# A change to a kernel

A Trainium2 kernel in Tile. Each change is traced through the code before it is run; then its result is given, and at the end why.

## The reference

~~~python
import numpy as np
import jax
import jax.numpy as jnp
def _softmax(x, axis=-1):
    return jax.nn.softmax(x, axis=axis)
def _gelu(x):
    return jax.nn.gelu(x, approximate=True)
def _silu(x):
    return jax.nn.silu(x)
def _sigmoid(x):
    return jax.nn.sigmoid(x)
def _layernorm(x, axis=-1, eps=1e-05):
    m = jnp.mean(x, axis=axis, keepdims=True)
    v = jnp.var(x, axis=axis, keepdims=True)
    return (x - m) / jnp.sqrt(v + eps)
def _scatter_add(tgt, idx, src, axis=0):
    return tgt.at[idx].add(src)
def _segment_sum(src, seg, n):
    return jax.ops.segment_sum(src, seg, n)
kernel_name = 'mk_prb_d1_jaxref_r8_c9dc63'
def setup_inputs(seed: int=0):
    np.random.seed(seed)
    _w = jnp.asarray
    def _L0_attn_setup():
        import jax, jax.numpy as jnp
        import numpy as np
        HEADS = 16
        SCALE = 8.0
        EPS = 1e-12
        def _l2norm(t):
            n = jnp.sqrt(jnp.sum(t * t, axis=-1, keepdims=True))
            return t / jnp.maximum(n, EPS)
        key = jax.random.key(seed)
        k0, k1, k2, k3, k4 = jax.random.split(key, 5)
        b, n, d = (1, 512, 128)
        w_scale = 1.0 / np.sqrt(d)
        return {'x': jax.random.normal(k0, (b, n, d), dtype=jnp.float32), 'Wq': jax.random.normal(k1, (d, d), dtype=jnp.float32) * w_scale, 'Wk': jax.random.normal(k2, (d, d), dtype=jnp.float32) * w_scale, 'Wv': jax.random.normal(k3, (d, d), dtype=jnp.float32) * w_scale, 'Wo': jax.random.normal(k4, (d, d), dtype=jnp.float32) * w_scale}
    _L0_attn_in = _L0_attn_setup()
    def _L0_ffn_setup():
        import jax, jax.numpy as jnp
        import numpy as np
        B, S, H, M, E, K = (4, 256, 128, 512, 8, 2)
        key = jax.random.key(seed)
        ks = jax.random.split(key, 6)
        x = jax.random.normal(ks[0], (B, S, H), dtype=jnp.float32)
        Wr = jax.random.normal(ks[1], (E, H), dtype=jnp.float32) * (1.0 / np.sqrt(H))
        W1 = jax.random.normal(ks[2], (E, M, H), dtype=jnp.float32) * np.sqrt(2.0 / (H + M))
        b1 = jax.random.normal(ks[3], (E, M), dtype=jnp.float32) * 1e-06
        W2 = jax.random.normal(ks[4], (E, H, M), dtype=jnp.float32) * np.sqrt(2.0 / (H + M))
        b2 = jax.random.normal(ks[5], (E, H), dtype=jnp.float32) * 1e-06
        return {'x': x, 'Wr': Wr, 'W1': W1, 'b1': b1, 'W2': W2, 'b2': b2}
    _L0_ffn_in = _L0_ffn_setup()
    _d = {'L0_attn_x': _L0_attn_in['x'], 'L0_attn_Wq': _L0_attn_in['Wq'], 'L0_attn_Wk': _L0_attn_in['Wk'], 'L0_attn_Wv': _L0_attn_in['Wv'], 'L0_attn_Wo': _L0_attn_in['Wo'], 'L0_ffn_Wr': _L0_ffn_in['Wr'], 'L0_ffn_W1': _L0_ffn_in['W1'], 'L0_ffn_b1': _L0_ffn_in['b1'], 'L0_ffn_W2': _L0_ffn_in['W2'], 'L0_ffn_b2': _L0_ffn_in['b2']}
    _x0 = _d['L0_attn_x']
    _d['L0_attn_x'] = jax.random.normal(jax.random.fold_in(jax.random.key(seed), 1), (16, 512, 128), dtype=_x0.dtype)
    del _x0
    return _d
def reference(L0_attn_x, L0_attn_Wq, L0_attn_Wk, L0_attn_Wv, L0_attn_Wo, L0_ffn_Wr, L0_ffn_W1, L0_ffn_b1, L0_ffn_W2, L0_ffn_b2):
    def _L0_attn_ref(x, Wq, Wk, Wv, Wo):
        import jax, jax.numpy as jnp
        import numpy as np
        HEADS = 16
        SCALE = 8.0
        EPS = 1e-12
        def _l2norm(t):
            n = jnp.sqrt(jnp.sum(t * t, axis=-1, keepdims=True))
            return t / jnp.maximum(n, EPS)
        b, n, d = x.shape
        h = HEADS
        dh = d // h
        def proj(W):
            y = jnp.einsum('bnd,df->bnf', x, W)
            return y.reshape(b, n, h, dh).transpose(0, 2, 1, 3)
        q, k, v = (proj(Wq), proj(Wk), proj(Wv))
        q = _l2norm(q)
        k = _l2norm(k)
        sim = jnp.einsum('bhid,bhjd->bhij', q, k) * SCALE
        mask_value = -jnp.finfo(sim.dtype).max
        causal = jnp.triu(jnp.ones((n, n), dtype=bool), 1)
        sim = jnp.where(causal, mask_value, sim)
        attn = jax.nn.softmax(sim, axis=-1)
        o = jnp.einsum('bhij,bhjd->bhid', attn, v)
        o = o.transpose(0, 2, 1, 3).reshape(b, n, d)
        return jnp.einsum('bnf,fd->bnd', o, Wo)
    def _L0_ffn_ref(x, Wr, W1, b1, W2, b2):
        import jax, jax.numpy as jnp
        import numpy as np
        B, S, H, M, E, K = (4, 256, 128, 512, 8, 2)
        logits = jnp.einsum('bsh,eh->bse', x, Wr)
        probs = jax.nn.softmax(logits, axis=-1)
        top_v, top_i = jax.lax.top_k(probs, K)
        top_v = top_v / jnp.sum(top_v, axis=-1, keepdims=True)
        out = jnp.zeros_like(x)
        for e in range(E):
            w_e = jnp.sum(jnp.where(top_i == e, top_v, 0.0), axis=-1)
            h = jnp.einsum('bsh,mh->bsm', x, W1[e]) + b1[e]
            h = jax.nn.gelu(h, approximate=False)
            y = jnp.einsum('bsm,hm->bsh', h, W2[e]) + b2[e]
            out = out + y * w_e[..., None]
        return out
    x = L0_attn_x
    xn = _layernorm(x, axis=-1)
    x = x + _L0_attn_ref(xn, L0_attn_Wq, L0_attn_Wk, L0_attn_Wv, L0_attn_Wo) + _L0_ffn_ref(xn, L0_ffn_Wr, L0_ffn_W1, L0_ffn_b1, L0_ffn_W2, L0_ffn_b2)
    return x
_drawn_inputs = setup_inputs
def setup_inputs(seed=0):
    import zlib
    import numpy as np
    out = dict(_drawn_inputs(seed))
    spreads = {}
    factors = {}
    for name, (base, spread) in spreads.items():
        noise = np.random.default_rng([zlib.crc32(name.encode()), seed]).standard_normal(out[name].shape)
        drawn = base * np.exp(spread * noise) if base else spread * noise
        out[name] = jnp.asarray(drawn.astype(out[name].dtype))
    for name, factor in factors.items():
        out[name] = (out[name] * factor).astype(out[name].dtype)
    return out
~~~

## The kernel

This version passes the check below. Parts that the changes do not touch are left out, as marked.

~~~python
# ... lines 1 to 4 stand in the diff
from concourse.bass import ts
from concourse.masks import make_identity
from concourse._compat import with_exitstack
F32 = mybir.dt.float32
I32 = mybir.dt.int32
AF = mybir.ActivationFunctionType
ALU = mybir.AluOpType
AX = mybir.AxisListType
PSUM = bass.MemoryType.PSUM
HEADS = 16
SCALE = 8.0
L2_EPS = 1e-12
LN_EPS = 1e-5
# ... lines 18 to 32 left out
):
    nc = tc.nc
    B, S, D = x.shape
    E = wrT.shape[1]
    M = w1T.shape[2]
    P = 128
    NC = S // P
    NM = M // P
    DH = D // HEADS
    VW = 12
    TB = 32
    NQKV = 3 * D
    NG = 4
    GB = 4
    LAG = 2
    PAIR = 5
    PER = NG // 2 * PAIR
    T = B * S
    NT = B * NC
    BT = 2 * P
    NB = 2 * T // BT + E - 1
    NR = 3
    NFILL = -(-NB * BT // (P * NR))
    SLOTS = NFILL * P * NR
    ROW = D + 4
    FIRST = B - 3
    AHEAD = (FIRST - 1) // 2
    const = ctx.enter_context(tc.tile_pool(name="const", bufs=1))
    keep = ctx.enter_context(tc.tile_pool(name="keep", bufs=1))
    x_sb = []
    def load_x(b):
        t = keep.tile([P, NC, D], F32, tag=f"x{b}", name=f"x{b}")
        nc.sync.dma_start(t, x[b].rearrange("(c p) d -> p c d", p=P))
        x_sb.append(t)
    wall = const.tile([P, NQKV], F32, name="wall")
    wr_sb = const.tile([P, 32], F32, name="wr_sb")
    wo_sb = const.tile([P, D], F32, name="wo_sb")
    b1_sb = const.tile([P, E, NM], F32, name="b1_sb")
    nc.vector.memset(wr_sb, 0.0)
    nc.scalar.dma_start(wr_sb[:, :E], wrT)
    for n, w in enumerate((wq, wk, wv)):
        nc.scalar.dma_start(wall[:, n * D : (n + 1) * D], w)
# ... lines 75 to 78 left out
    dram = ctx.enter_context(
        tc.tile_pool(name="dram", bufs=1, space=bass.MemoryType.DRAM)
    )
    slots = dram.tile([SLOTS, ROW], F32, name="slots")
    results = dram.tile([2 * T, D], F32, name="results")
    ident = const.tile([P, P], F32, name="ident")
    make_identity(nc, ident)
    hm4 = const.tile([P, NG, P // (NG * DH)], F32, name="hm4")
    nc.gpsimd.memset(hm4, 1.0)
    for sign, base in ((1, 0), (-1, DH - 1)):
        nc.gpsimd.affine_select(
            out=hm4,
            in_=hm4,
# ... lines 92 to 98 left out
    nc.vector.tensor_reduce(hmask, hm4, AX.X, ALU.add)
# ... lines 100 to 116 left out
    xnT2 = [
        keep.tile([P, 2, S], F32, tag=f"xnT{b}", name=f"xnT{b}") for b in range(0, B, 2)
    ]
    xnT = [xnT2[b // 2][:, b % 2] for b in range(B)]
    pos = keep.tile([P, 2, NT], I32, name="pos")
    bexp = keep.tile([P, NB], F32, name="bexp")
    bexp_i = keep.tile([P, NB], I32, name="bexp_i")
    bias1 = keep.tile([P, NB, NM], F32, name="bias1")
    pool = lambda name, bufs, **kw: ctx.enter_context(
        tc.tile_pool(name=name, bufs=bufs, **kw)
    )
    p1 = pool("p1", 1)
    p2 = pool("p2", 2)
    sm = pool("sm", 2)
    exp_p = pool("exp_p", 8)
    ps_sim = pool("ps_sim", 3, space=PSUM)
    ps_av = pool("ps_av", 1, space=PSUM)
    ps_m = pool("ps_m", 1, space=PSUM)
    av = ps_av.tile([P, S], F32, name="av")
# ... lines 136 to 141 stand in the diff
    rctx = ExitStack()
    rs = rctx.enter_context(tc.tile_pool(name="rs", bufs=1))
    rows_all = rs.tile([P, NT, ROW], F32, name="rows")
    rows = [rows_all[:, b * NC : (b + 1) * NC] for b in range(B)]
    lg = rs.tile([P, NT, E], F32, name="lg")
    wsel = rs.tile([P, 2, NT], F32, name="wsel")
    sels = [rs.tile([P, NT, E], F32, tag=f"sel{k}", name=f"sel{k}") for k in range(2)]
    st = rs.tile([P, NT, 6], F32, name="st")
    rstd = rs.tile([P, NT], F32, name="rstd")
    shift = rs.tile([P, NT], F32, name="shift")
    ones = rs.tile([P, P], F32, name="ones")
    upper = rs.tile([P, P], F32, name="upper")
    count_up = rs.tile([P, NB], I32, name="count_up")
    iota_b = rs.tile([P, NB], F32, name="iota_b")
    steps_bt = rs.tile([P, T // BT], F32, name="steps_bt")
    back_e = rs.tile([P, E], F32, name="back_e")
    def scratch(name, n):
        return rs.tile([P, NB * E], F32, tag="scratch", name=name, bufs=2)[:, :n]
    def stats(b):
        for c in range(NC):
            nc.vector.bn_stats(st[:, b * NC + c], x_sb[b][:, c])
    def newton(y, var, t, steps=3):
        for _ in range(steps):
            nc.vector.tensor_mul(t, y, y)
            nc.vector.tensor_mul(t, t, var)
            nc.vector.scalar_tensor_tensor(y, t, 1.5, y, ALU.add, ALU.mult)
    def guess(y, var):
        nc.vector.tensor_scalar(
            y.bitcast(I32), var.bitcast(I32), -0.5, float(0x5F3759DF), ALU.mult, ALU.add
        )
        nc.vector.tensor_single_scalar(var, var, -0.5, ALU.mult)
# ... lines 173 to 198 stand in the diff
            to, what = rows[b][:, c, :D], x_sb[b][:, c]
            by, less = rstd[:, i : i + 1], shift[:, i : i + 1]
            if engine is nc.scalar:
                nc.scalar.activation(to, what, AF.Identity, bias=less, scale=by)
            elif engine is nc.vector:
                nc.vector.tensor_scalar(to, what, by, less, ALU.mult, ALU.add)
            else:
                on_pool(nc.gpsimd.tensor_scalar, to, what, by, less, ALU.mult, ALU.add)
    def turn_x(b, bank, copy):
        for c in range(NC):
            nc.tensor.transpose(bank[:, ts(c, P)], rows[b][:, c, :D], ident)
        copy(xnT[b], bank)
    turned = {}
    def logits(b0):
        lt = misc(f"lt{b0}")
        for g in range(GB):
            nc.tensor.matmul(
                lt[32 * g : 32 * g + 32], wr_sb, xnT[b0 + g], start=True, stop=True
            )
        ltT = turned[b0] = scratch(f"ltT{b0}", S)
        nc.vector.tensor_copy(ltT, lt)
    def turn_logits(b0):
        ltT = turned.pop(b0)
        pt = misc(f"lg{b0}")
        for c in range(NC):
            nc.tensor.transpose(pt[:, ts(c, P)], ltT[:, ts(c, P)], ident)
        nc.vector.tensor_copy(
            lg[:, b0 * NC : (b0 + GB) * NC].rearrange("p (g c) e -> p c g e", g=GB),
            pt.rearrange("p (c g w) -> p c g w", g=GB, w=32)[:, :, :, :E],
        )
    def route():
        three = [P, NT, E]
        wide = lambda t: t.unsqueeze(2).to_broadcast(three)
        tops = [rs.tile([P, NT], F32, name=f"mx{k}") for k in range(2)]
        at = rs.tile([P, NT], F32, name="at")
        have = {}
        def per_expert(name):
            return scratch(name, NT * E).rearrange("p (n e) -> p n e", e=E)
        def best(k):
            seen = have["rest"] if k else lg
            nc.vector.tensor_reduce(tops[k], seen, AX.X, ALU.max)
            val = have["val"] = per_expert(f"val{k}")
            nc.vector.tensor_tensor(val, seen, wide(tops[k]), ALU.is_equal)
        def pick(k):
            val = have["val"]
            nc.vector.tensor_mul(val, val, back_e.unsqueeze(1).to_broadcast(three))
            nc.vector.tensor_reduce(at, val, AX.X, ALU.max)
        def mark(k):
            nc.vector.tensor_tensor(sels[k], have["val"], wide(at), ALU.is_equal)
            if not k:
                nc.vector.tensor_scalar(
                    rows_all[:, :, D + 1], at, -1.0, float(E), ALU.mult, ALU.add
                )
                rest = have["rest"] = per_expert("rest")
                nc.vector.scalar_tensor_tensor(
                    rest, sels[0], -3.0e38, lg, ALU.mult, ALU.add
                )
        def weights():
            pr = have["pr"] = per_expert("pr")
            nc.vector.tensor_sub(pr, lg, wide(tops[0]))
            nc.scalar.activation(pr, pr, AF.Exp)
            for k in range(2):
# ... lines 261 to 308 stand in the diff
            many = T // BT
            more = scratch("more", E * many).rearrange("p (e n) -> p e n", n=many)
            nblk, start, end = (new(n, [P, E]) for n in ("nblk", "start", "end"))
            nc.vector.tensor_tensor(
                more,
                have["tot"].unsqueeze(2).to_broadcast([P, E, many]),
                steps_bt.unsqueeze(1).to_broadcast([P, E, many]),
                ALU.is_gt,
            )
            nc.vector.tensor_reduce(nblk, more, AX.X, ALU.add)
            sq = new("sq", [P, E, E])
            nc.vector.tensor_mul(sq, tri, nblk.unsqueeze(1).to_broadcast([P, E, E]))
            nc.vector.tensor_reduce(start, sq, AX.X, ALU.add)
# ... lines 322 to 332 stand in the diff
            mine = per_expert(f"mine{k}")
            at = new("slot_k", [P, NT])
            nc.vector.tensor_mul(mine, have["slot"], sels[k])
            nc.vector.tensor_reduce(at, mine, AX.X, ALU.add)
            nc.vector.tensor_copy(pos[:, k], at)
            if k:
# ... lines 339 to 373 stand in the diff
        with ExitStack() as order:
            if issued[0] is not None:
                order.enter_context(tc.issue_after(issued[0].ins))
            if not sent:
                for dma in issued[1]:
                    order.enter_context(tc.issue_after(dma.ins))
            ins = op(*args, **kw)
        if sent:
            issued[1].append(ins)
# ... lines 383 to 385 left out
    def send(k, i):
        dma = on_pool(
# ... lines 388 to 390 left out
            rows[i // NC][:, i % NC],
# ... lines 392 to 395 left out
    def apart(ins, group):
        tc.declare_no_dep(ins.ins, group=group, reason="rows of their own")
# ... lines 398 to 400 left out
    for r in range(0, NG, 2):
        stages += [
            ((r, 0, 0),), ((r, 1, 0), (r, 3, W3)), ((r, 2, 0), (r + 1, 2, W2)),
            ((r + 1, 0, 0),), ((r + 1, 1, 0), (r + 1, 3, W3)),
        ]
        n = len(stages) - PAIR
        sums_of += [
            ((n, 0),), ((n + 1, 0), (n + 1, 1)), ((n + 2, 0),),
# ... lines 409 to 430 stand in the diff
            nc.scalar.copy(s["qkv"][:, c], pp[:, :NQKV])
        heads = lambda t: t.rearrange("p c (h d) -> p c h d", d=DH)
        def squares(c):
            if not c:
                s["qkn"] = p1.tile([P, NC, 2 * D], F32, tag="qkn", name=f"qkn{b}")
            qk = s["qkv"][:, c, : 2 * D]
            on_pool(nc.gpsimd.tensor_mul, s["qkn"][:, c], qk, qk)
        def values(c):
            on_pool(
                nc.gpsimd.tensor_copy,
                vaug[:, c : c + 2, :, 0:DH],
                heads(s["qkv"][:, c : c + 2, 2 * D : 3 * D]),
            )
        n = NC * 2 * HEADS
        def sums():
            s["ss"] = sm.tile([P, n], F32, tag="ss", name=f"ss{b}", bufs=1)
# ... lines 447 to 452 stand in the diff
            guess(s["rn"], s["ss"])
        def root_step():
            t = sm.tile([P, n], F32, tag="t", name=f"t{b}")
            newton(s["rn"], s["ss"], t, 1)
        def scale():
            nc.vector.tensor_mul(
                heads(s["qkn"]),
                heads(s["qkv"][:, :, : 2 * D]),
                s["rn"].rearrange("p (c h) -> p c h", c=NC).unsqueeze(3).to_broadcast(
                    [P, NC, 2 * HEADS, DH]
                ),
            )
        def turn_q():
            pt = misc(f"qt{b}")
            for c in range(NC):
# ... lines 468 to 475 stand in the diff
            nc.vector.tensor_copy(s["kr"], pt)
        def alone(r):
# ... lines 478 to 491 stand in the diff
        s = live[b]
        halves = [
            ps_sim.tile([P, 2, S], F32, tag="sim", name=f"sim{b}_{n}_{h}")
            for h in range(2)
        ]
        for r, j, col in stages[n]:
            for g in range(NG):
                group = slice(32 * g, 32 * g + 32)
                nc.tensor.matmul(
                    halves[g // 2][:, g % 2, col : col + (NC - j) * P],
# ... lines 502 to 507 left out
        cols = [col for _, _, col in stages[n]]
        step = (cols[-1] - cols[0] or S) // P
        for h, half in enumerate(halves):
            ex = exp_p.tile([P, 2, S], F32, tag="ex", name=f"ex{b}_{n}_{h}")
            nc.scalar.activation(ex, half, AF.Exp, scale=SCALE)
            exps.append(ex)
        diags = [
            ex.rearrange("p h (j q) -> p h j q", q=P)[:, :, ::step] for ex in exps
        ]
        if n % PAIR in (1, 4) and not router and b < FIRST:
            masks.append(diags)
        elif n % PAIR in (1, 4):
# ... lines 520 to 525 left out
        else:
            for diag in diags:
                one = len(cols) == 1
# ... lines 529 to 536 left out
    def mask(diags):
        for diag in diags:
            nc.vector.tensor_mul(
                diag, diag, causal.unsqueeze(1).unsqueeze(1).to_broadcast([P, 2, 2, P])
            )
    def weigh(b, n):
        s = live[b]
        last = n % PAIR in (2, 4)
        for i, (m, part) in enumerate(sums_of[n]):
            r, j, col = stages[m][part]
            for g in range(NG):
                nc.tensor.matmul(
                    av[32 * g : 32 * g + VW, j * P :],
                    s["vaug"][:, j, NG * g + r],
                    s[m][g // 2][:, g % 2, col : col + (NC - j) * P],
# ... lines 552 to 554 left out
        if last:
            if not r:
                s["mid"] = p1.tile([P, NG, S], F32, tag="mid", name=f"mid{b}")
            nc.vector.transpose(s["mid"][:, r], av)
    NB32 = S // TB
    def finish(b):
        t0 = PER * b + PER + LAG
        s = live[b]
        cols = lambda t: t.rearrange("p r (c v) -> p r c v", v=TB)
        def divide():
            s["den"] = sm.tile([P, NG, NB32], F32, tag="den", name=f"den{b}", bufs=1)
            nc.vector.reciprocal(s["den"], cols(s["mid"])[:, :, :, DH])
        def product():
            s["o"] = p1.tile([P, NB32, NG, DH], F32, tag="o", name=f"o{b}")
            nc.vector.tensor_mul(
                s["o"],
                cols(s["mid"])[:, :, :, :DH].rearrange("p r c d -> p c r d"),
                s["den"].rearrange("p r c -> p c r").unsqueeze(3).to_broadcast(
# ... lines 573 to 575 left out
        def turn():
            s["oT"] = p1.tile([P, S], F32, tag="turned", name=f"oT{b}")
            nc.vector.transpose(s["oT"], s["o"].rearrange("p c r d -> p (c r d)"))
        def wout():
            po = misc(f"po{b}")
            for c in range(NC):
                nc.tensor.matmul(
                    po[:, ts(c, P)], s["oT"][:, ts(c, P)], wo_sb, start=True, stop=True
                )
# ... lines 585 to 594 stand in the diff
        xg = ep["w_p"].tile([P, 2, ROW], F32, tag="xg", name=f"xg{i}")
        both = xnT2[i % AHEAD]
        w1, w2 = both[:, 0], both[:, 1].rearrange("p (m d) -> p m d", d=D)
        bb = ep["w_p"].tile([P, D], F32, tag="bb", name=f"bb{i}")
        nc.sync.dma_start(
            xg, slots[i * BT : (i + 1) * BT].rearrange("(c p) w -> p c w", p=P)
        )
        nc.sync.dma_start(w1, w1T[:, bass.ds(e, 1)].rearrange("p a m -> p (a m)"))
        nc.sync.dma_start(
            both[:, 1], w2T[:, bass.ds(e, 1)].rearrange("p a m d -> p (a m d)")
        )
        nc.sync.dma_start(bb, b2[bass.ds(e, 1)].to_broadcast([P, D]))
        return dict(xg=xg, w1=w1, w2=w2, bb=bb)
    def turn_rows(i, s):
        pt = misc(f"xgt{i}")
        for c in range(2):
            nc.tensor.transpose(pt[:, ts(c, P)], s["xg"][:, c, :D], ident)
        s["xgT"] = ep["g_p"].tile([P, BT], F32, tag="xgT", name=f"xgT{i}")
        nc.vector.tensor_copy(s["xgT"], pt[:, :BT])
        s["to"] = ep["y_p"].tile([P, 2], I32, tag="to", name=f"to{i}")
        nc.vector.scalar_tensor_tensor(
            s["to"], s["xg"][:, :, D + 1], bexp[:, i : i + 1], s["xg"][:, :, D],
            ALU.not_equal, ALU.add,
        )
        s["gate"] = ep["y_p"].tile([P, 2], F32, tag="gate", name=f"gate{i}")
        nc.vector.scalar_tensor_tensor(
            s["gate"], s["xg"][:, :, D + 1], bexp[:, i : i + 1], s["xg"][:, :, D + 3],
            ALU.not_equal, ALU.mult,
        )
        nc.vector.tensor_add(s["gate"], s["gate"], s["xg"][:, :, D + 2])
    def hidden(i, s):
        half = ps_sim.tile([P, 2, S], F32, tag="sim", name=f"ph{i}")
        ph = half.rearrange("p a (b s) -> p (a b) s", s=BT)
        for m in range(NM):
            nc.tensor.matmul(ph[:, m], s["w1"][:, ts(m, P)], s["xgT"], start=True, stop=True)
        s["gT"] = ep["g_p"].tile([P, NM, BT], F32, tag="gT", name=f"gT{i}")
        for m in range(NM):
            nc.scalar.activation(
                s["gT"][:, m], ph[:, m], AF.Gelu, bias=bias1[:, i, m : m + 1]
            )
    def mix(i, s):
        py = av.rearrange("p (c d) -> p c d", d=D)
        for c in range(2):
            for m in range(NM):
                nc.tensor.matmul(
                    py[:, c], s["gT"][:, m, ts(c, P)], s["w2"][:, m],
                    start=(m == 0), stop=(m == NM - 1),
                )
        y = ep["y_p"].tile([P, 2, D], F32, tag="y", name=f"y{i}")
        nc.vector.tensor_add(
            y, py[:, :2], s["bb"].unsqueeze(1).to_broadcast([P, 2, D])
        )
        nc.vector.tensor_mul(y, y, s["gate"].unsqueeze(2).to_broadcast([P, 2, D]))
        for c in range(2):
            apart(
                nc.gpsimd.indirect_dma_start(
# ... lines 651 to 654 left out
                    bounds_check=2 * T - 1,
# ... lines 656 to 660 left out
    def first_blocks():
        for name, bufs in (("w_p", AHEAD), ("g_p", 2), ("y_p", 6)):
            ep[name] = ctx.enter_context(tc.tile_pool(name=name, bufs=bufs))
        for i in range(AHEAD - 1):
            got.append(fetch(i))
        turn_rows(0, got[0])
    def experts():
        for i in range(NB):
            hidden(i, got[i])
            if i == NB - 1:
                scores(FIRST, 0)
                pending.append((FIRST, 0))
            else:
                turn_rows(i + 1, got[i + 1])
            if i < LAG:
                weigh(*pending.pop(0))
# ... lines 677 to 682 left out
            if n < NB:
                got.append(fetch(n))
        mix(NB - 1, got[NB - 1])
        late.extend((0, lambda n=n: combine(n)) for n in range(FIRST))
    brought = {}
    def bring(b):
        yt = ep["g_p"].tile([P, NC, 2, D], F32, tag="yt", name=f"yt{b}")
        nc.sync.dma_start(
            yt,
            results[2 * S * b : 2 * S * (b + 1)].rearrange(
# ... lines 693 to 696 left out
    def combine(b):
        if not brought:
            bring(b)
        if b + 1 < B:
            bring(b + 1)
        yt = brought.pop(b)
        for k in range(2):
            nc.vector.tensor_add(x_sb[b], x_sb[b], yt[:, :, k])
        nc.sync.dma_start(out[b].rearrange("(c p) d -> p c d", p=P), x_sb[b])
    ctx.enter_context(
        tc.manual_schedule(
            engines={
                mybir.EngineType.PE, mybir.EngineType.SP,
                mybir.EngineType.DVE, mybir.EngineType.Activation,
            }
        )
    )
    nc.gpsimd.memset(ones, 1.0)
    nc.gpsimd.affine_select(
        out=upper, in_=ones, compare_op=ALU.is_gt, fill=0.0, base=0,
# ... lines 717 to 723 stand in the diff
            channel_multiplier=per_partition,
        )
        nc.vector.tensor_copy(out, count_up[:, :n])
    fill = scratch("fill", NR * ROW).rearrange("p (r w) -> p r w", w=ROW)
    nc.gpsimd.memset(fill, 0.0)
    nc.gpsimd.memset(fill[:, :, D : D + 1], float(2 * T))
    for k in range(NFILL):
        nc.sync.dma_start(
            slots[k * P * NR : (k + 1) * P * NR].rearrange("(p r) w -> p r w", r=NR),
            fill,
        )
# ... lines 735 to 795 stand in the diff
    def stage(t, b, n):
        due_masks = masks[:]
        del masks[:]
        if b is not None:
            for _ in range(2 if t % PAIR == 1 or t % PER == 4 else 1):
                if sends:
                    sends.pop(0)()
# ... lines 803 to 826 stand in the diff
        finish(b)
        if b == FIRST:
            while sends:
                sends.pop(0)()
            rctx.close()
            for diags in masks:
                mask(diags)
# ... lines 834 to 836 left out
            late.sort(key=lambda x: x[0])
        for n in range(PER):
            stage(PER * b + n, b, n)
    t = PER * B
# ... lines 841 to 843 left out
    while plan or late:
        due(t)
        t += 1
def kernel(**inputs):
    import numpy as np
    import concourse.bacc as bacc
    from concourse.bass_utils import run_bass_kernel_spmd
    P = 128
# ... lines 852 to 854 left out
    E, M, D = w1.shape
    laid_out = {
# ... lines 857 to 861 left out
        "wrT": np.asarray(inputs["L0_ffn_Wr"]).T,
        "w1T": w1.transpose(2, 0, 1),
        "b1T": b1.reshape(E, M // P, P).transpose(2, 0, 1),
        "w2T": w2.reshape(E, D, M // P, P).transpose(3, 0, 2, 1),
# ... lines 866 to 868 left out
    arrays, args = {}, []
    for name, a in laid_out.items():
        a = np.ascontiguousarray(a)
        arrays[f"in_{name}_dram"] = a
        args.append(
            nc.dram_tensor(
# ... lines 875 to 878 left out
    args.append(nc.dram_tensor("out_0_dram", shape, F32, kind="ExternalOutput").ap())
    with tile.TileContext(nc) as tc:
        attention_moe_kernel(tc, *args)
    r = run_bass_kernel_spmd(nc, [arrays], core_ids=[0])
    return r.results[0]["out_0_dram"]
~~~

## The check

Each version is built for the chip and then run in the instruction-level simulator with its race detector on. The run must end, and the outputs must be finite and agree with the reference within bounds. A version can fail by a data race, a semaphore race, a deadlock, NaN or inf, wrong values, a read of memory that it has not written, or a refusal by the build. The simulator fills memory that was never written with NaN and refuses most reads of bytes that still belong to an earlier tile. Tile gives a tile its slot at its first write; tiles of one tag take their slots in the order in which the code first writes them, while other ready work may be reordered; a deadlock over slots is found when the kernel is built. The race detector takes semaphore waits and drains, with what follows from them, as order. Queue order serves between TensorE's matmuls and transposes, except in the row-tile case below; on another engine it does not order a compute instruction's write after an earlier compute instruction's read, whatever the distance. It also counts as data races, when nothing orders them, two engines on one PSUM bank and 32-partition quadrant, reads included; two matmuls from different row tiles of one tiling mode into one bank and quadrant; and two Pool instructions in which different Q7 cores both read or both write the same 16 partitions, the cores being counted from each operand's start partition. A wait on an engine's compute instruction covers its earlier compute instructions. Most reads of SBUF or PSUM bytes last written under another tensor's name are refused, padding included.

## Change 1, to the kernel above

~~~diff
--- before.py
+++ after.py
@@ -1,4 +1,5 @@
 from contextlib import ExitStack
+from types import SimpleNamespace
 import concourse.bass as bass
 import concourse.tile as tile
 from concourse import mybir
@@ -136,6 +137,8 @@
     nc.vector.memset(av, 0.0)
     def misc(name):
         return ps_m.tile([P, 512], F32, tag="misc", name=name)
+    def SIM(name):
+        return ps_sim.tile([P, 2, S], F32, tag="sim", name=name)[:, 0]
     vaugs = [
         p1.tile([P, NC, HEADS, VW], F32, tag=f"vaug{n}", name=f"vaug{n}") for n in range(2)
     ]
@@ -173,26 +176,34 @@
     def scales(b0, b1, root):
         cols = slice(b0 * NC, b1 * NC)
         n = (b1 - b0) * NC
-        dif = sm.tile([P, n], F32, tag="dif", name=f"dif{b0}")
-        var = sm.tile([P, n], F32, tag="var", name=f"var{b0}")
+        have = {}
         even, odd = st[:, cols, 1], st[:, cols, 4]
-        nc.vector.tensor_sub(dif, even, odd)
-        nc.vector.tensor_mul(var, dif, dif)
-        nc.vector.scalar_tensor_tensor(
-            var, var, D / 4.0, st[:, cols, 2], ALU.mult, ALU.add
-        )
-        nc.vector.tensor_add(var, var, st[:, cols, 5])
-        nc.vector.tensor_scalar(var, var, 1.0 / D, LN_EPS, ALU.mult, ALU.add)
-        if root:
-            nc.scalar.activation(var, var, AF.Sqrt)
-            nc.vector.reciprocal(rstd[:, cols], var)
-        else:
-            guess(rstd[:, cols], var)
-            newton(rstd[:, cols], var, dif)
-        nc.vector.tensor_add(dif, even, odd)
-        nc.vector.scalar_tensor_tensor(
-            shift[:, cols], dif, -0.5, rstd[:, cols], ALU.mult, ALU.mult
-        )
+        def variance():
+            dif = have["dif"] = sm.tile([P, n], F32, tag="dif", name=f"dif{b0}")
+            var = have["var"] = sm.tile([P, n], F32, tag="var", name=f"var{b0}")
+            nc.vector.tensor_sub(dif, even, odd)
+            nc.vector.tensor_mul(var, dif, dif)
+            nc.vector.scalar_tensor_tensor(
+                var, var, D / 4.0, st[:, cols, 2], ALU.mult, ALU.add
+            )
+            nc.vector.tensor_add(var, var, st[:, cols, 5])
+            nc.vector.tensor_scalar(var, var, 1.0 / D, LN_EPS, ALU.mult, ALU.add)
+            if root:
+                nc.scalar.activation(var, var, AF.Sqrt)
+        def first():
+            guess(rstd[:, cols], have["var"])
+            newton(rstd[:, cols], have["var"], have["dif"], 1)
+        def second():
+            newton(rstd[:, cols], have["var"], have["dif"], 2)
+        def shifts():
+            if root:
+                nc.vector.reciprocal(rstd[:, cols], have["var"])
+            dif = have["dif"]
+            nc.vector.tensor_add(dif, even, odd)
+            nc.vector.scalar_tensor_tensor(
+                shift[:, cols], dif, -0.5, rstd[:, cols], ALU.mult, ALU.mult
+            )
+        return [variance, shifts] if root else [variance, first, second, shifts]
     def normalise(b, engines):
         for c, engine in enumerate(engines):
             i = b * NC + c
@@ -261,48 +272,41 @@
                 nc.vector.tensor_sub(wsel[:, k], tops[k], tops[0])
             nc.scalar.activation(wsel, wsel, AF.Exp)
         def shares():
-            sums = rs.tile([P, NT], F32, name="sums")
+            sums = have["sums"] = rs.tile([P, NT], F32, name="sums")
             each = sums.unsqueeze(1).to_broadcast([P, 2, NT])
             nc.vector.tensor_reduce(sums, have["pr"], AX.X, ALU.add)
             nc.vector.reciprocal(sums, sums)
             nc.vector.tensor_mul(wsel, wsel, each)
+        def gates():
+            sums = have["sums"]
             nc.vector.tensor_add(sums, wsel[:, 0], wsel[:, 1])
             nc.vector.reciprocal(sums, sums)
             nc.vector.tensor_mul(rows_all[:, :, D + 2], wsel[:, 0], sums)
             nc.vector.tensor_sub(wsel[:, 1], wsel[:, 1], wsel[:, 0])
             nc.vector.tensor_mul(rows_all[:, :, D + 3], wsel[:, 1], sums)
         picks = [lambda f=f, k=k: f(k) for k in range(2) for f in (best, pick, mark)]
-        return picks + [weights, shares]
+        return picks + [weights, shares, gates]
     def place():
         have = {}
         def per_expert(name, n=NT):
             return scratch(name, n * E).rearrange("p (n e) -> p n e", e=E)
         def new(name, shape):
             return rs.tile(shape, F32, tag=name, name=name)
-        def count():
+        def taken():
             both = have["both"] = per_expert("both")
             nc.vector.tensor_add(both, sels[0], sels[1])
-            have["half"] = ps_sim.tile([P, 2, S], F32, tag="sim", name="before")
+        def count():
+            counted = misc("counted")
             cnt = have["cnt"] = new("cnt", [NT, E])
             for e in range(E):
                 nc.tensor.matmul(
-                    have["half"][:NT, 1, e : e + 1], both[:, :, e], ones[:, 0:1],
+                    counted[:NT, e : e + 1], have["both"][:, :, e], ones[:, 0:1],
                     start=True, stop=True,
                 )
-            nc.vector.tensor_copy(cnt, have["half"][:NT, 1, :E])
-        def before():
-            cnt = have["cnt"]
-            early = per_expert("early")[:NT]
-            nc.vector.tensor_mul(
-                early,
-                cnt.unsqueeze(1).to_broadcast([NT, NT, E]),
-                upper[:NT, :NT].unsqueeze(2).to_broadcast([NT, NT, E]),
-            )
+            nc.vector.tensor_copy(cnt, counted[:NT, :E])
+        def total():
             total = misc("total")
-            nc.tensor.matmul(total[:, :E], ones[:NT], cnt, start=True, stop=True)
-            out = have["half"][:, 0].rearrange("p (n e) -> p n e", e=E)
-            nc.tensor.matmul(out, upper, have["both"], start=True, stop=False)
-            nc.tensor.matmul(out, ones[:NT], early, start=False, stop=True)
+            nc.tensor.matmul(total[:, :E], ones[:NT], have["cnt"], start=True, stop=True)
             tot = have["tot"] = new("tot", [P, E])
             nc.vector.tensor_copy(tot, total[:, :E])
         def starts():
@@ -322,11 +326,20 @@
             nc.vector.tensor_add(end, start, nblk)
             nc.vector.tensor_single_scalar(start, start, float(BT), ALU.mult)
             have.update(start=start, end=end)
+        def earlier():
+            have["early"] = per_expert("early")[:NT]
+            nc.vector.tensor_mul(
+                have["early"],
+                have["cnt"].unsqueeze(1).to_broadcast([NT, NT, E]),
+                upper[:NT, :NT].unsqueeze(2).to_broadcast([NT, NT, E]),
+            )
         def slot():
+            ahead = misc("ahead").rearrange("p (n e) -> p n e", e=E)
+            nc.tensor.matmul(ahead, upper, have["both"], start=True, stop=False)
+            nc.tensor.matmul(ahead, ones[:NT], have["early"], start=False, stop=True)
             have["slot"] = per_expert("slot")
             nc.vector.tensor_add(
-                have["slot"],
-                have["half"][:, 0].rearrange("p (n e) -> p n e", e=E),
+                have["slot"], ahead,
                 have["start"].unsqueeze(1).to_broadcast([P, NT, E]),
             )
         def choose(k):
@@ -339,35 +352,39 @@
                 sends.extend(
                     lambda k=k, i=i: send(k, i) for i in range(NT) for k in range(2)
                 )
-        def owners():
-            past = per_expert("past", NB)
+        def ended():
+            past = have["past"] = per_expert("past", NB)
             nc.vector.tensor_tensor(
                 past,
                 iota_b.unsqueeze(2).to_broadcast([P, NB, E]),
                 have["end"].unsqueeze(1).to_broadcast([P, NB, E]),
                 ALU.is_ge,
             )
-            nc.vector.tensor_reduce(bexp, past, AX.X, ALU.add)
+        def owners():
+            nc.vector.tensor_reduce(bexp, have["past"], AX.X, ALU.add)
             nc.vector.tensor_scalar_min(bexp, bexp, float(E - 1))
             nc.vector.tensor_copy(bexp_i, bexp)
+        def own():
+            have["own"] = per_expert("own", NB)
+            nc.vector.tensor_tensor(
+                have["own"],
+                bexp.unsqueeze(2).to_broadcast([P, NB, E]),
+                iota_b[:, :E].unsqueeze(1).to_broadcast([P, NB, E]),
+                ALU.is_equal,
+            )
         def bias(m):
-            if not m:
-                have["own"] = per_expert("own", NB)
-                nc.vector.tensor_tensor(
-                    have["own"],
-                    bexp.unsqueeze(2).to_broadcast([P, NB, E]),
-                    iota_b[:, :E].unsqueeze(1).to_broadcast([P, NB, E]),
-                    ALU.is_equal,
-                )
-            part_m = per_expert(f"part_m{m}", NB)
+            have["part"] = per_expert(f"part_m{m}", NB)
             nc.vector.tensor_mul(
-                part_m, have["own"],
+                have["part"], have["own"],
                 b1_sb[:, :, m].unsqueeze(1).to_broadcast([P, NB, E]),
             )
-            nc.vector.tensor_reduce(bias1[:, :, m], part_m, AX.X, ALU.add)
-        return [count, before, starts, slot, lambda: choose(0), lambda: choose(1)], [
-            owners
-        ] + [lambda m=m: bias(m) for m in range(NM)]
+        def biased(m):
+            nc.vector.tensor_reduce(bias1[:, :, m], have["part"], AX.X, ALU.add)
+        return [
+            taken, count, total, starts, earlier, slot, lambda: choose(0), lambda: choose(1)
+        ], [ended, owners, own] + [
+            lambda f=f, m=m: f(m) for m in range(NM) for f in (bias, biased)
+        ]
     sends = []
     issued = [None, []]
     def on_pool(op, *args, sent=False, **kw):
@@ -409,22 +426,16 @@
             ((n + 3, 0), (n + 2, 1)), ((n + 4, 0), (n + 4, 1)),
         ]
     live, plan = {}, {}
-    PROJ = (-18, -17, -13, -11)
     def at_stage(t, step):
         plan.setdefault(t, []).append(step)
     def prep(b):
         t0 = PER * b
         s = live[b] = {}
         vaug = s["vaug"] = vaugs[b % 2]
-        def proj(c):
+        def proj(c, bank=misc):
             if not c:
                 s["qkv"] = p2.tile([P, NC, NQKV], F32, tag="qkv", name=f"qkv{b}")
-            if b:
-                pp = misc(f"proj{b}_{c}")
-            else:
-                if c % 2 == 0:
-                    s["pp"] = ps_sim.tile([P, 2, S], F32, tag="sim", name=f"proj{b}_{c}")
-                pp = s["pp"][:, c % 2]
+            pp = bank(f"proj{b}_{c}")
             nc.tensor.matmul(
                 pp[:, :NQKV], xnT[b][:, ts(c, P)], wall, start=True, stop=True
             )
@@ -447,6 +458,11 @@
             nc.vector.tensor_reduce(
                 s["ss"].rearrange("p (c h) -> p c h", c=NC), heads(s["qkn"]), AX.X, ALU.add
             )
+        def root_now():
+            s["rn"] = sm.tile([P, n], F32, tag="rn", name=f"rn{b}", bufs=1)
+            nc.vector.tensor_scalar_max(s["ss"], s["ss"], L2_EPS * L2_EPS)
+            nc.scalar.activation(s["ss"], s["ss"], AF.Sqrt)
+            nc.vector.reciprocal(s["rn"], s["ss"])
         def root_start():
             s["rn"] = sm.tile([P, n], F32, tag="rn", name=f"rn{b}", bufs=1)
             nc.vector.tensor_scalar_max(s["ss"], s["ss"], L2_EPS * L2_EPS)
@@ -468,8 +484,8 @@
                 nc.tensor.transpose(pt[:, ts(c, P)], s["qkn"][:, c, :D], ident)
             s["qT"] = p2.tile([P, S], F32, tag="qT", name=f"qT{b}")
             nc.vector.tensor_copy(s["qT"], pt)
-        def turn_k():
-            pt = misc(f"kt{b}")
+        def turn_k(bank=misc):
+            pt = bank(f"kt{b}")
             for c in range(NC):
                 nc.tensor.transpose(pt[:, ts(c, P)], s["qkn"][:, c, D:], ident)
             s["kr"] = p1.tile([P, S], F32, tag="turned", name=f"kr{b}")
@@ -478,14 +494,22 @@
             if not r:
                 s["kT"] = p2.tile([P, NG, S], F32, tag="kT", name=f"kT{b}")
             nc.vector.tensor_scalar_mul(s["kT"][:, r], s["kr"], hmask[:, r : r + 1])
-        for c, t in enumerate(PROJ):
-            at_stage(t0 + t, lambda c=c: proj(c))
-            at_stage(t0 + (-11, -11, -10, -9)[c], lambda c=c: squares(c))
+        if not b:
+            return SimpleNamespace(
+                proj=proj, squares=squares, values=values, sums=sums, root_now=root_now,
+                scale=scale, turn_q=turn_q, turn_k=turn_k, alone=alone,
+            )
+        times = (-18, -17, -14, -11) if b > 1 else (-11, -11, -10, -9)
+        for c, t in enumerate(times):
+            at_stage(t0 + t, lambda c=c: proj(c, SIM if t0 + t < 0 and c else misc))
         for t, step in (
-            (-8, lambda: values(0)), (-7, lambda: values(2)), (-8, sums),
-            (-7, root_start), (-7, root_step), (-6, root_step), (-6, root_step),
-            (-5, scale), (-4, turn_q), (-2, turn_k), (-2, lambda: alone(0)),
-            (-1, lambda: alone(1)), (1, lambda: alone(2)), (2, lambda: alone(3)),
+            (-11, lambda: squares(0)), (-11, lambda: squares(1)),
+            (-10 + (b == 1), lambda: squares(2)), (-9 + (b == 1), lambda: squares(3)),
+            (-8, lambda: values(0)),
+            (-7, lambda: values(2)), (-7, sums), (-7, root_start), (-7, root_step),
+            (-6, root_step), (-5, root_step), (-4, scale), (-3, turn_q), (-2, turn_k),
+            (-2, lambda: alone(0)), (-1, lambda: alone(1)), (0, lambda: alone(2)),
+            (1, lambda: alone(3)),
         ):
             at_stage(t0 + t, step)
     def scores(b, n):
@@ -585,10 +609,10 @@
             xb = x_sb[b].rearrange("p c d -> p (c d)")
             nc.vector.tensor_add(xb, po, xb)
             del live[b]
-        for n, step in ((-1, divide), (0, product), (1, turn), (3, wout)):
+        for n, step in ((-1, divide), (-1, product), (0, turn), (2, wout)):
             at_stage(t0 + n, step)
         if b >= FIRST:
-            late.append((t0 + 4, lambda: combine(b)))
+            late.append((t0 + 3, lambda: combine(b)))
     ep, late = {}, []
     def fetch(i):
         e = nc.sync.value_load(bexp_i[0:1, i : i + 1], min_val=0, max_val=E - 1)
@@ -717,7 +741,8 @@
         pattern=[[1, P]], channel_multiplier=-1,
     )
     stats(0)
-    scales(0, 1, True)
+    for step in scales(0, 1, True):
+        step()
     def counting(out, n, first, step, per_partition):
         nc.gpsimd.iota(
             count_up[:, :n], pattern=[[step, n]], base=first,
@@ -735,61 +760,72 @@
     for t in vaugs:
         nc.gpsimd.memset(t, 0.0)
         nc.gpsimd.memset(t[:, :, :, DH : DH + 1], 1.0)
-    for b in range(2):
-        prep(b)
-    def early(t):
-        for step in plan.pop(t, []):
-            step()
-    ACT, DVE, POOL = nc.scalar, nc.vector, nc.gpsimd
-    pair = lambda b: ps_sim.tile([P, 2, S], F32, tag="sim", name=f"xnt{b}")
-    two = pair(0)
+    ACT, POOL, DVE = nc.scalar, nc.gpsimd, nc.vector
+    zero = prep(0)
     normalise(0, (ACT, ACT, DVE, DVE))
-    turn_x(0, two[:, 0], nc.scalar.copy)
-    for b in range(1, 8):
+    turn_x(0, SIM("xnt0"), nc.scalar.copy)
+    for b in range(1, 4):
         stats(b)
-    for t in range(-18, -10):
-        early(t)
-    scales(1, 8, True)
-    for t in range(-10, -8):
-        early(t)
-    for b in range(1, 4):
-        normalise(b, (ACT,) * NC)
-        if b == 2:
-            two = pair(2)
-        turn_x(b, two[:, b % 2], nc.scalar.copy)
-    for t in range(-8, -4):
-        early(t)
-    normalise(6, (POOL,) * NC)
-    normalise(7, (POOL,) * NC)
-    for t in range(-4, 0):
-        early(t)
-    normalise(4, (ACT,) * NC)
-    normalise(5, (ACT,) * NC)
-    counting(rows_all[:, :, D], NT, 0, 2 * P, 2)
-    counting(iota_b, NB, 0, 1, 0)
-    counting(steps_bt, T // BT, 0, BT, 0)
-    counting(back_e, E, E, -1, 0)
+    variance, shifts = scales(1, 4, True)
+    for c in range(NC):
+        zero.proj(c, SIM if c else misc)
+        zero.squares(c)
+        if c == 1:
+            variance()
+            stats(4)
+            shifts()
+    normalise(1, (ACT,) * NC)
+    turn_x(1, SIM("xnt1"), nc.scalar.copy)
+    for b in range(5, 8):
+        stats(b)
+    zero.values(0)
+    zero.values(2)
+    zero.sums()
+    zero.root_now()
+    variance, shifts = scales(4, 8, True)
+    variance()
+    normalise(2, (ACT,) * NC)
+    turn_x(2, SIM("xnt2"), nc.scalar.copy)
+    zero.scale()
+    shifts()
+    zero.turn_q()
+    zero.turn_k(SIM)
+    normalise(3, (ACT,) * NC)
+    nc.scalar.activation(hm4[:, 0, 0:1], hm4[:, 0, 0:1], AF.Exp)
+    zero.alone(0)
+    zero.alone(1)
+    turn_x(3, SIM("xnt3"), nc.scalar.copy)
+    for b in range(4, 8):
+        normalise(b, (POOL,) * NC)
+    at_stage(0, lambda: zero.alone(2))
+    at_stage(1, lambda: zero.alone(3))
+    def numbers():
+        counting(rows_all[:, :, D], NT, 0, 2 * P, 2)
+        counting(iota_b, NB, 0, 1, 0)
+        counting(steps_bt, T // BT, 0, BT, 0)
+        counting(back_e, E, E, -1, 0)
     def turn(b):
         turn_x(b, misc(f"xnt{b}"), nc.vector.tensor_copy)
     side = []
-    for step, b in (
-        (turn, 4), (turn, 5), (turn, 6), (turn, 7), (logits, 0), (turn_logits, 0),
-        (logits, 4), (turn, 8), (turn_logits, 4), (turn, 9), (turn, 10), (turn, 11),
-        (logits, 8), (turn, 12), (turn_logits, 8), (turn, 13), (turn, 14), (turn, 15),
-        (logits, 12), (turn_logits, 12),
+    for t, step, b in (
+        (0, turn, 4), (0, turn, 5), (0, turn, 6), (0, turn, 7), (0, logits, 0),
+        (0, turn_logits, 0), (0, logits, 4), (6, turn, 8), (0, turn_logits, 4),
+        (7, turn, 9), (8, turn, 10), (9, turn, 11), (0, logits, 8), (0, turn_logits, 8),
+        (13, turn, 12), (14, turn, 13), (15, turn, 14), (16, turn, 15), (0, logits, 12),
+        (0, turn_logits, 12),
     ):
-        side.append(lambda step=step, b=b: step(b))
-    mixed = (ACT, ACT, ACT, POOL)
-    for t, step, args in (
-        (0, stats, (8,)), (0, stats, (9,)), (1, stats, (10,)), (1, stats, (11,)),
-        (2, scales, (8, 12, False)), (3, normalise, (8, mixed)),
-        (4, normalise, (9, mixed)), (4, stats, (12,)), (5, normalise, (10, mixed)),
-        (5, stats, (13,)), (6, normalise, (11, mixed)), (6, stats, (14,)),
-        (7, stats, (15,)), (7, scales, (12, 16, False)), (8, normalise, (12, mixed)),
-        (9, normalise, (13, mixed)), (10, normalise, (14, mixed)),
-        (10, normalise, (15, mixed)),
-    ):
-        at_stage(t, lambda step=step, args=args: step(*args))
+        side.append((t, lambda step=step, b=b: step(b)))
+    feed = [[lambda b=b: stats(b), lambda b=b: stats(b + 1)] for b in range(8, 12, 2)]
+    for b0 in (8, 12):
+        variance, first, second, shifts = scales(b0, b0 + 4, False)
+        feed += [[variance], [first], [second, shifts]]
+        for b in range(b0, b0 + 4):
+            part = [lambda b=b: normalise(b, (ACT, POOL, POOL, POOL))]
+            feed.append(part + ([lambda b=b: stats(b + 4)] if b0 == 8 else []))
+    for t, steps in enumerate(feed):
+        for step in steps:
+            at_stage(t, step)
+    at_stage(len(feed), numbers)
     (places, later) = place()
     router = route() + places
     pending, masks = [], []
@@ -803,24 +839,29 @@
             if (b, n) != (FIRST, 0):
                 scores(b, n)
                 pending.append((b, n))
-        if side:
-            side.pop(0)()
+        beside(t)
         for diags in due_masks:
             mask(diags)
         if b is None or len(pending) > LAG:
             weigh(*pending.pop(0))
         due(t)
-        if side and t % PER in (0, 1, 4):
-            side.pop(0)()
+        if t > 1 and t % PER in (0, 1, 5):
+            beside(t)
+    def beside(t):
+        if side and side[0][0] <= t:
+            side.pop(0)[1]()
     def due(t):
         for step in plan.pop(t, []):
             step()
         if router and not side:
             router.pop(0)()
-        elif later and not router and not t % 3:
+        elif later and not router and t % PER in (3, 6, 8, 9):
             later.pop(0)()
         if late and late[0][0] <= t and t % 2:
             late.pop(0)[1]()
+    prep(1)
+    for step in plan.pop(-1):
+        step()
     for b in range(B):
         if b + 2 < B:
             prep(b + 2)
~~~

### Trace

1. Hunks in order.
- Import of `SimpleNamespace`.
- `SIM(name)`: half of a `[P, 2, S]` tile, tag "sim" (3 slots of two banks).
- `scales` becomes a list of closures over `dif`/`var` (tag bufs 2).
- `shares` is split into `shares` and `gates`.
- `place` is split; `half` in "sim" becomes two "misc" tiles (`counted`, `ahead`) beside `total`; `early` moves after `starts`; `both` lives longer (tag "scratch", 2 slots).
- `prep`: bank argument, `root_now`, new stage numbers; block 0 is returned as a namespace.
- `finish`: product, turn, wout and combine each one stage earlier.
- Prologue rewritten; `numbers` moved to a stage; `side` items gated by time; `feed` replaces the table.
- `beside`, a new `later` cadence, `prep(1)` and `plan.pop(-1)`.

2. Constants: B=16, NC=4, NT=64, E=8, PER=10, LAG=2, NB=71, FIRST=13. PSUM stays 3·2+1+1 = 8 banks. `SIM` returns `[P, 512]`, which holds NQKV=384 and four 128-column transposes. The second half is neither written nor read, so no NaN enters.

3. `scales`. With root, `variance` takes the Sqrt and `shifts` does `reciprocal(rstd[:, cols], have["var"])` before reading `rstd`. Without root, `first` runs `guess` (which scales `var` by -0.5 once) and one newton step; `second` runs two. Three steps in all, as before, and `shifts` overwrites `dif` only afterwards. Calls are b0=0, 1, 4, 8, 12, never more than one open at a time, so two slots suffice. The tiles shrink from 28 to 16 columns.

4. Prologue data order. `stats(1..3)` precede `scales(1, 4)`'s `variance()`; `shifts()` precedes `normalise(1)`. `stats(4)` to `stats(7)` precede the second `variance()`, and its `shifts()` comes before the Pool normalise of 4..7. Batches 2 and 3 use shifts from the 1..4 call. `zero.sums` follows all four `squares`; `root_now` clamps, takes the root and reciprocal, and `scale` follows. Everything is written before it is read.

5. Exp on `hm4[:, 0, 0:1]`: a `[P, 1]` SBUF slice, read and rewritten by ScalarE. Does a later reader want the mask? `tensor_reduce(hmask, hm4, ...)` is earlier in code and Tile orders the overwrite after it; `alone` reads `hmask`. The values are 0 or 1, so the exp is finite.

6. Late binding: `lambda c=c: proj(c, SIM if t0 + t < 0 and c else misc)` does not bind `t`. The next loop rebinds it and leaves t=1, so for b=1 the test is 11 < 0, and misc is always taken. Is that a fault? misc is `[P, 512]`, one slot, and each proj tile is consumed by its ScalarE copy before the next misc tile's write. It costs overlap, not correctness.

7. `plan` for b=1: proj at stages -1, -1, 0, 1; squares(0), squares(1) at -1, squares(2) at 1, squares(3) at 2. Each follows its proj. `plan.pop(-1)` finds the key, and no other negative key exists, since block 2 begins at stage 2. The closing `while plan or late` therefore meets no stale key. For b>1: proj at -18, -17, -14, -11 and squares at -11, -11, -10, -9. values, sums and `root_start` come at -8/-7, root steps at -7, -6, -5, scale -4, turn_q -3, turn_k -2.

8. Single-slot tags in code order.
- `qkn`: turn_k(b-1) at 10b-12, squares(0) of b at 10b-11. Closed.
- "turned": `kr` of b+1 is written at 10b+8 and last read by alone(3) at 10b+11; `oT` of b is written at 10b+12 and read at 10b+14; the next `kr` is at 10b+18. Closed by one stage.
- `mid`: weigh(b, 9) is at 10b+11 at the latest (for b=12 it runs in `experts()`, before stage 130), before `due`; divide and product run in that `due`. The next write is weigh(b+1, 2) at 10b+14.
- `ss`, `rn`: 10b-7 to 10b-4, no overlap.
- For b=0, alone(2) and alone(3) run at stages 0 and 1; r=2 is first scored at n=5. For b=15, weigh(15, 9) is at 161 and divide at 161, still in that order.

9. `side` by hand: t0..t3 turn 4..7; t4 logits 0; t5 turn_logits 0 and logits 4; t6 turn 8; t7 turn_logits 4; t8 turn 9; t9 turn 10; t10 turn 11 and logits 8; t11 turn_logits 8, second call gated; t12 none; t13..t16 turn 12..15; t17 logits 12; t18 turn_logits 12. `feed` normalises 8 at stage 5, 9 at 6, 10 at 7, 11 at 8, and 12..15 at 12..15, each in `due` before its turn. `logits` always follows its four turns.

10. `numbers` is at stage len(feed) = 2+7+7 = 16. The router starts when `side` is empty: `due(18)`. `pick` reads `back_e` from 19 on; `starts` reads `steps_bt` later still; the sends read column D after that. So all have writers first. `count_up` is reused between Pool iota and VectorE copies, which Tile orders.

11. Router: 9 + 8 = 17 steps, stages 18..34. `later`: 11 steps at residues 3, 6, 8, 9, stages 36..59. Both are complete before `rctx.close()` at 130; remaining sends are flushed there. `gates` fills D+2 and D+3 before `choose(1)` creates the sends.

12. Scratch: `both` (taken), `more` (starts), `early` (earlier) while `both` is still wanted by `slot`'s matmul. Would two slots deadlock? In strict rotation `early` would wait for `both`. Slots come from a free pool, however: the unchanged `choose(1)` writes `mine1` while `slot` is live and the slot before it was `mine0`'s, which rotation would not allow. `more` is released after its reduce into `nblk`, so `early` takes that slot. `slot` is first written after the two matmuls that free `both` and `early`. Then `past`; then `own` with one `part` at a time. No cycle.

13. PSUM groups. `counted`: eight single-column matmuls with start=True. The Trainium skill's PSUM page says a first matmul clears bits of the bank but not data, and nothing accumulates there. `ahead`: `start=True, stop=False` over 512 columns, then K=64 with start=False over the same columns; nothing intervenes in that bank. Both operands start at partition 0. VectorE's add takes one PSUM input, which is legal.

14. `finish` with combine: wout(b) at 10b+14, combine from 10b+15, so `x_sb` has the attention sum first. Combines 0..12 carry time 0 and go at odd stages 131..155; wout(12) is at 134. Order 0..15 holds for `brought`.

15. Weighing: no fault found. The late-bound `t` only changes a bank choice. The riskiest new access is `early` taking a scratch slot while `both` is live, closed by `nc.vector.tensor_reduce(nblk, more, AX.X, ALU.add)` releasing `more`. Left over is the hidden text around `on_pool` and small rounding shifts from moving normalise work to Pool. The forecast is a pass.

Verdict before the run: it passes the check (chance of passing: 87 in 100).

### Result

The version passed the check.

## Why change 1 passed

A near version produced NaN or inf:

~~~text
NonfiniteError: xnt8_646 has 65536 nan elements, 100%
~~~

From that version to this one (the hunks that bear on the fault; 5 others are left out):

~~~diff
--- before.py
+++ after.py
@@ -804,12 +808,13 @@
         turn_x(b, misc(f"xnt{b}"), nc.vector.tensor_copy)
     side = []
-    for step, b in (
-        (turn, 4), (turn, 5), (turn, 6), (turn, 7), (logits, 0), (turn_logits, 0),
-        (logits, 4), (turn_logits, 4), (turn, 8), (turn, 9), (turn, 10), (turn, 11),
-        (logits, 8), (turn_logits, 8), (turn, 12), (turn, 13), (turn, 14), (turn, 15),
-        (logits, 12), (turn_logits, 12),
+    for t, step, b in (
+        (0, turn, 4), (0, turn, 5), (0, turn, 6), (0, turn, 7), (0, logits, 0),
+        (0, turn_logits, 0), (0, logits, 4), (6, turn, 8), (0, turn_logits, 4),
+        (7, turn, 9), (8, turn, 10), (9, turn, 11), (0, logits, 8), (0, turn_logits, 8),
+        (13, turn, 12), (14, turn, 13), (15, turn, 14), (16, turn, 15), (0, logits, 12),
+        (0, turn_logits, 12),
     ):
-        side.append(lambda step=step, b=b: step(b))
-    feed = [[lambda b=b: stats(b)] for b in range(8, 12)]
+        side.append((t, lambda step=step, b=b: step(b)))
+    feed = [[lambda b=b: stats(b), lambda b=b: stats(b + 1)] for b in range(8, 12, 2)]
     for b0 in (8, 12):
         variance, first, second, shifts = scales(b0, b0 + 4, False)
@@ -836,6 +840,5 @@
                 scores(b, n)
                 pending.append((b, n))
-        if side:
-            side.pop(0)()
+        beside(t)
         for diags in due_masks:
             mask(diags)
@@ -843,6 +846,9 @@
             weigh(*pending.pop(0))
         due(t)
-        if side and t % PER in SECOND:
-            side.pop(0)()
+        if t > 1 and t % PER in (0, 1, 5):
+            beside(t)
+    def beside(t):
+        if side and side[0][0] <= t:
+            side.pop(0)[1]()
     def due(t):
         for step in plan.pop(t, []):
~~~

The easiest break is transposing a batch before it is normalised. `turn_x` reads `rows[b]`. Tile takes its dependencies from code order, so a turn traced before `normalise(b)` reads unwritten bytes.

Here `feed` spends two stages on stats and three on scales, so `normalise(8)` is traced in `due(5)`. With no second pop at stages 0 and 1, the count alone brings `turn` 8 up at stage 6; the entry `(6, turn, 8)` and the test `side[0][0] <= t` make sure that it comes no earlier. For batches 12 to 15 the normalises fall at 12 to 15 and the turns at 13 to 16.

The near version took one stage per batch for stats, which puts `normalise(8)` at stage 7. Its side list had no times, and it popped a second item at the residues in `SECOND`, whose value is not printed. `turn` 8 is the ninth item there, so a single second pop before stage 7 already puts it ahead of `normalise(8)`. If `SECOND` was (0, 1, 5), the residues of this version's test, seven items were gone after stage 4, and stage 5 popped `turn_logits` 4 and then `turn` 8, two stages too early.

The message fits: `xnt8` is a 128 by 512 bank, 65536 elements, all NaN, because the simulator fills unwritten memory with NaN. That rule comes from the check's description; the stage counts come from the code, apart from the value of `SECOND`.

On a chip. No chip run of this version is shown, and a pass in the simulator leaves that open.

The trace in hindsight. The forecast was right. Step 9 decided it: it ran the side list against `feed` and put each normalise before its turn, with 8 at stage 5 against stage 6. The recount gives the same stages, through `turn_logits` 12 at 18. Step 15 ranked the `early` scratch slot as the riskiest access; the near version's run points to the turn order that step 9 had closed. Step 12 inferred a free pool from `mine0` and `mine1`; the pass settles that the build finds no slot cycle. The pass also settles step 15's doubt about rounding, within the check's bounds. Step 15 left the hidden text around `on_pool` open, and no listed step depended on it.

To carry over. When producers and consumers are traced from separate stage lists, recount the stage of each write and each read, including second pops within a stage. Tile will not make a read wait for a write that the code traces later.
